# A change to a kernel

A Trainium2 kernel in raw Bass. Each change is traced through the code before it is run; then its result is given, and at the end why.

## The inputs

From the reference program:

~~~python
kernel_name = 'mk_macaron_d1_jaxref_r8_43d6f5'
~~~

The reference program's inputs, by name, type and shape:

~~~text
L0_attn_x: float32 [4, 1024, 256]
L0_attn_w_q: float32 [256, 256]
L0_attn_w_k: float32 [256, 256]
L0_attn_w_v: float32 [256, 256]
L0_attn_w_o: float32 [256, 256]
L0_attn_gate: float32 [1]
L0_attn_memories: float32 [4, 256, 256]
L0_attn_memory_norms: float32 [4, 256]
L0_ffn_w_gate: float32 [1024, 256]
L0_ffn_w_up: float32 [1024, 256]
L0_ffn_w_down: float32 [256, 1024]
~~~

## The kernel

This version passes the check below. Parts that the changes do not touch are left out, as marked.

~~~python
from contextlib import ExitStack
import concourse.bass as bass
from concourse import mybir
F32 = mybir.dt.float32
F32R = mybir.dt.float32r
BF16 = mybir.dt.bfloat16
ALU = mybir.AluOpType
ACT = mybir.ActivationFunctionType
AX = mybir.AxisListType
P = 128
B, S, D, F = 4, 1024, 256, 1024
HEADS, HD, MEM = 16, 16, 4
TOK = B * S
TILES = TOK // P
CT = 4
CW = CT * P
CHUNKS = TILES // CT
DK = D // P
FK = F // P
LN_EPS, MEM_EPS = 1e-5, 1e-6
SCALE = float(HD) ** -0.5
GROUPS, GH = 4, 4
BT = S // P
PARTS = 6 * HD
ROWS = PARTS + 3
VW = 2 * HD
# ... lines 27 to 33 left out
class Tally:
    def __init__(self, sem, credit=0, step=1):
        self.sem, self.credit, self.step = sem, credit, step
    def after(self, i):
        return (i + (self.credit + 1)) * self.step
    def give(self, eng):
        if self.credit:
            eng.sem_inc(self.sem, self.credit * self.step)
def quads():
    out = []
    for qc, kbs in enumerate(((0, 1, 2, 3), (4, 0, 5, 1, 6, 2, 7, 3))):
# ... lines 45 to 48 left out
QUADS = quads()
NQ = len(QUADS)
FIRST_QUAD, LAST_QUAD = (0, CT), (CT - 1, NQ - 1)
# ... lines 52 to 67 left out
def after_groups(b, g, k):
    return (b + 1, g + k - GROUPS) if g + k >= GROUPS else (b, g + k)
RING = 3
# ... lines 71 to 73 left out
BEGIN = (7, 9, NQ)
PE_COL, PE_DIAG, DVE_UNIT, ACT_COL, ACT_STEP, POOL_MASK, HOP = 0.42, 280, 690, 0.84, 170, 350, 60
def timeline(next1, next2):
    walk1 = [(1, u) for u in range(NU0, NU)] * next1 + [(2, u) for u in range(NU0)] * next2
    walk2 = []
    for i in range(1, NQ + next1):
# ... lines 80 to 88 stand in the diff
    width = sum(w for _, _, w, _ in QUADS)
    out, units, dealt, walked = [], 0, 0, 0
    all1 = len(walk1) * CW
    t = dve = act = pool = o_free = 0
    ring = [900, 900, 1500]
    read, probs = [900, 1800], {0: 2500}
    while walk2 or units < len(walk1):
        ready = ring[-RING]
        if walk2:
            step = walk2[0]
            if step[0] == "scores2":
# ... lines 100 to 107 stand in the diff
                ready = 1e9
        early = walk2 and next2 and (dealt * width > all1 * (walked + LEAD)
                                     or len(walk2) > 1 and len(walk1) - units <= KEEP)
        if units < len(walk1) and not early and (not walk2 or ring[-RING] <= t or ready > ring[-RING]):
            ahead, u = walk1[units]
            t = max(t, ring[-RING]) + CW * PE_COL + (PE_DIAG if UNITS[u][5] == 3 else 0)
            dve = max(dve, t + HOP) + DVE_UNIT
            ring.append(dve + HOP)
            out.append(("scores1", ahead, u))
            units, dealt = units + 1, dealt + CW
            if units == min(NU - NU0 + RING, len(walk1)):
                walk2.insert(0, ("maxrows", 1, 1))
# ... lines 120 to 123 left out
        if step[0] == "scores2":
            _, _, w, diag = QUADS[step[1] % NQ]
            t += 2 * w * PE_COL
            walked += w / 2
            act = max(act, t + HOP) + 2 * w * ACT_COL + ACT_STEP
            read[step[2]] = probs[step[1]] = act + HOP
            if diag:
                pool = max(pool, act + HOP) + POOL_MASK
                probs[step[1]] = pool + HOP
        elif step[0] == "pv":
            t += 4 * QUADS[step[1]][2] * PE_COL + 60
            if step[1] in LAST_QUAD:
                act = max(act, t + HOP) + CW * ACT_COL + ACT_STEP
# ... lines 137 to 146 stand in the diff
            ring.append(dve + HOP)
    return out
LEAD = 100
# ... lines 150 to 156 stand in the diff
        out.append([])
        for step, *a in steps:
            ringed = step in RING_STEPS
            out[-1].append((step, a, n if ringed else None))
            n += ringed
    return out
def turns(last):
    return numbered([timeline(not last or g + 1 < GROUPS, not last or g + 2 < GROUPS) for g in range(GROUPS)], 0)
def count(turn_list):
    return sum(n is not None for steps in turn_list for _, _, n in steps)
PER_BATCH = count(turns(False))
_START = ([("scores1", 0, u) for u in range(NU0 + RING)] + [("maxrows", 0, 0)]
          + [("scores1", 0, u) for u in range(NU0 + RING, NU)] + [("scores1", 1, u) for u in range(RING)]
# ... lines 170 to 172 left out
def ring_bank(n):
    return (n if n >= 0 else n + PER_BATCH) % RING
def ring_before(n):
    return next(k for k in range(n - 1, n - 2 * RING, -1) if ring_bank(k) == ring_bank(n))
def build(nc, x, wg, wu, wd, wq, wk, wv, wo, memT, norms, gate, out):
    ctx = ExitStack()
    with ctx:
        def sem(name):
            return ctx.enter_context(nc.semaphore(name))
        def sb(name, shape, dt=F32, where=ctx):
            return where.enter_context(nc.sbuf_tensor(name, shape, dt))
        def pair(name, shape, where=ctx):
            return sb(name + "_h", shape, F32R, where), sb(name + "_l", shape, F32R, where)
        def first(n):
            return isinstance(n, int) and n == 0
        def is_last(c):
            return isinstance(c, int) and c == CHUNKS - 1
        q_parts = nc.dram_tensor("q_parts", [3, D, TOK], BF16, kind="Internal").ap()
# ... lines 191 to 197 stand in the diff
        wos = pair("wo", [P, DK, D])
        ident = sb("ident", [P, P])
        ident_b = sb("ident_b", [P, P], BF16)
        ones_b = sb("ones_b", [P, GH * S // P], BF16)
        mean_w = sb("mean_w", [P, P])
        xT = pair("xT", [P, DK, CW])
# ... lines 204 to 207 left out
        gate_sb = sb("gate_sb", [P, 1])
        gate_e = sb("gate_e", [P, 1])
        gate_d = sb("gate_d", [P, 1])
        g_mem = sb("g_mem", [P, 1])
# ... lines 212 to 218 stand in the diff
            wqs, wks, wvs = (pair(n, [P, DK, D], att) for n in ("wq", "wk", "wv"))
            with ExitStack() as r:
                wqkvo_raw = sb("wqkvo_raw", [P, 4, DK, D], F32, r)
                memT_raw = sb("memT_raw", [P, MEM, DK, D], F32, r)
# ... lines 223 to 226 left out
            sig = pair("sig", [P, DK, S], att)
            xTp = pair("xTp", [P, DK, CW], att)
            elu = sb("elu", [P, DK, CW], F32, att)
            rest = sb("rest", [P, 2, CW], F32, att)
            part = [sb(f"part_{n}", [P, 2, CW], BF16, att) for n in "hml"]
# ... lines 232 to 246 left out
            coef = sb("coef", [P, BT, MEM], F32, att)
            silu = sb("silu", [P, 2, CW], F32, att)
            gT = pair("gT", [P, FK, CW], att)
        with ExitStack() as r:
            Q, K, Vg = ([None] * GROUPS for _ in range(3))
            def slot(g):
                Q[g] = sb(f"Q{g}", [P, 2, GH, CW], BF16, r)
                K[g] = sb(f"K{g}", [P, GH, S], BF16, r)
# ... lines 255 to 271 stand in the diff
            return big[i // 2][:, (i % 2) * CW:(i % 2 + 1) * CW]
        x0_in, x1_in, xr_in = sem("x0_in"), sem("x1_in"), sem("xr_in")
        w_in = {n: sem(f"{n}_in") for n in ("wd", "wqkvo", "memT", "small")}
        up_in = {n: [sem(f"{n}{i}_in") for i in range(UP)] for n in ("wg", "wu")}
# ... lines 276 to 278 left out
        class Ln:
            def __init__(self, tag, xT):
# ... lines 281 to 285 left out
                self.xh_done, self.xl_done = sem("xh_done" + tag), sem("xl_done" + tag)
        ln_f, ln_p = Ln("_f", xT), Ln("_p", xTp)
        class Ffn:
            def __init__(self, tag):
                self.second = tag == "2"
                self.g_ready, self.u_ready = Tally(sem("g_ready" + tag)), Tally(sem("u_ready" + tag))
                self.silu_done = Tally(sem("silu_done" + tag), 2)
                self.mul_done = Tally(sem("mul_done" + tag), 2)
                self.hi_done = Tally(sem("hi_done" + tag))
                self.lo_done = Tally(sem("lo_done" + tag), 2)
                self.gated = gated2 if self.second else silu
                self.d_ready = Tally(sem("d_ready" + tag), 1)
# ... lines 298 to 304 stand in the diff
                return c * (2 * CT) + (CT if is_last(c) else 2 * CT)
            def proj_at(self, c):
                return 0 if first(c) else c * (2 * CT) - CT
        ffn1, ffn2 = Ffn("1"), Ffn("2")
        sp_hi, sp_lo, mwo_ready = sem("sp_hi"), sem("sp_lo"), Tally(sem("mwo_ready"))
        mwo_hi, mwo_lo = sem("mwo_hi"), Tally(sem("mwo_lo"), 2)
        gate_step = sem("gate_step")
        va_ones = sem("va_ones")
        qk_ready = Tally(sem("qk_ready"))
        ph_done, rest_done = Tally(sem("ph_done")), Tally(sem("rest_done"), 4)
        pm_done, pl_done = Tally(sem("pm_done")), Tally(sem("pl_done"), 4)
        part_out = [Tally(sem(f"part_out{o}"), 1, 48) for o in range(2)]
        min_done, qe_done = Tally(sem("min_done")), Tally(sem("qe_done"))
        sf_done, sh_done, sl_done = Tally(sem("sf_done"), 2), Tally(sem("sh_done")), Tally(sem("sl_done"), 2)
        v_ready, v_free = Tally(sem("v_ready")), Tally(sem("v_free"))
        va_out = [Tally(sem(f"va_out{t}"), 1, 16) for t in range(CT)]
        raw_ready, raw_step = Tally(sem("raw_ready")), sem("raw_step")
        rawT_done, raw_turned = Tally(sem("rawT_done")), Tally(sem("raw_turned"))
        rel_ready, rexp_done, rmax_done = Tally(sem("rel_ready")), Tally(sem("rexp_done")), Tally(sem("rmax_done"))
        am_ready, am_done = Tally(sem("am_ready")), Tally(sem("am_done"), 2)
        am_step = sem("am_step")
        stack_in = [Tally(sem(f"stack_in{g}"), 0, 16 * 19) for g in range(GROUPS)]
        k_ones = [sem(f"k_ones{g}") for g in range(GROUPS)]
        ones_ok, ones_out = sem("ones_ok"), sem("ones_out")
        s_ready, ring_free = Tally(sem("s_ready")), Tally(sem("ring_free"))
        slots_ok, mx_done = sem("slots_ok"), Tally(sem("mx_done"))
        st_ready, p_done = Tally(sem("st_ready")), Tally(sem("p_done"), 2)
        masked, pv_done = Tally(sem("masked")), Tally(sem("pv_done"), 2)
        mT_ready = Tally(sem("mT_ready"), 1)
# ... lines 334 to 342 stand in the diff
            if not first(n):
                dve.wait_ge(ln.mv_done, n * CT)
                dve.wait_ge(ln.ve_done, n)
                apart(dve)
# ... lines 347 to 352 left out
        def pool_rstd(pool, ln, n):
            pool.wait_ge(ln.mv_done, n * CT + CT)
            if not first(n):
# ... lines 356 to 362 left out
        def dve_norm(dve, ln, n, chunk):
# ... lines 364 to 366 left out
            for t in range(CT):
                dve.tensor_scalar(xn[:, t, :], X[:, chunk * CT + t, :], ln.mv[:, t, 0:1], ln.rstd[:, t:t + 1],
                                  ALU.subtract, ALU.mult).then_inc(ln.xn_done, 1)
        def pe_xT(pe, ln, n, at):
            pe.wait_ge(ln.xn_done, n * CT + CT)
            if not first(n):
                pe.wait_ge(ln.xl_done, n * DK)
            for k in range(DK):
                for t in range(CT):
                    last = pe.transpose(at[k][:, t * P:(t + 1) * P], xn[:, t, k * P:(k + 1) * P], ident[:, :])
                last.then_inc(ln.xTr_done, 1)
        def act_xT(act, ln, n, at):
            for k in range(DK):
                act.wait_ge(ln.xTr_done, n * DK + (k + 1))
                act.activation(ln.xT[0][:, k, :], at[k][:, :], ACT.Copy).then_inc(ln.xh_done, 1)
        def dve_xT(dve, ln, n, at):
            for k in range(DK):
                dve.wait_ge(ln.xh_done, n * DK + (k + 1))
                dve.tensor_tensor(ln.xT[1][:, k, :], at[k][:, :], ln.xT[0][:, k, :].bitcast(F32),
                                  ALU.subtract).then_inc(ln.xl_done, 1)
        def products(pe, dst, w, x_, wi, xi, nk):
            n = 0
            for k in range(nk):
                for a, b in ((0, 0), (0, 1), (1, 0)):
                    last = pe.matmul(dst, wi(w[a], k), xi(x_[b], k), start=n == 0, stop=n == 3 * nk - 1)
                    n += 1
            return last
        def pe_up(pe, f, c, j):
            i = c * FK + j
            for w, dst, ready, free in ((wgs, half(j % 2), f.g_ready, f.silu_done),
                                        (wus, half(2 + j % 2), f.u_ready, f.mul_done)):
                pe.wait_ge(free.sem, free.after(i - 2))
                products(pe, dst, w, xT, lambda a, k: a[:, k, j * P:(j + 1) * P],
                         lambda a, k: a[:, k, :], DK).then_inc(ready.sem, 1)
# ... lines 401 to 408 stand in the diff
                    pe.wait_ge(f.lo_done.sem, f.lo_done.after(c * FK + j))
                for n, (a, b) in enumerate(((0, 0), (0, 1), (1, 0))):
                    last = pe.matmul(dst, gT[a][:, j, t * P:(t + 1) * P], wds[b][:, j, :],
                                     start=j == 0 and n == 0, stop=j == FK - 1 and n == 2)
            last.then_inc(f.d_ready.sem, 1)
        def pe_ffn_down(pe, f, c, t):
            pe.wait_ge(f.x_done.sem, f.x_done.after(f.down_at(c) + t - 2))
# ... lines 416 to 431 stand in the diff
                pe.wait_ge(f.x_done.sem, f.x_done.after(f.proj_at(c) + t - 2))
                pe.wait_ge(f.ol.sem, f.ol.after(c * DK + (DK - 1)))
                products(pe, dst, oT, wos, lambda a, k: a[:, k, t * P:(t + 1) * P],
                         lambda a, k: a[:, k, :], DK).then_inc(f.d_ready.sem, 1)
        def pe_ffn(pe, f, c, n_next):
            pe_ffn_up(pe, f, c, n_next is not None)
            if n_next is not None:
                pe_proj(pe, f, c + 1)
            for t in range(CT):
                if n_next is not None and t == CT - 1:
                    pe_xT(pe, ln_f, n_next, bank)
# ... lines 443 to 449 left out
        def act_hi(act, f, c, j):
# ... lines 451 to 453 left out
            act.activation(gT[0][:, j, :], f.gated[:, j % 2, :], ACT.Copy).then_inc(f.hi_done.sem, 1)
        def act_ffn(act, f, c, n_next):
            for j in range(FK):
# ... lines 457 to 459 left out
                if n_next is not None and j == 4:
                    act_proj(act, f, c + 1)
            act_hi(act, f, c, FK - 1)
            if n_next is not None:
# ... lines 464 to 475 stand in the diff
                dve.wait_ge(f.d_ready.sem, f.d_ready.after(i0 + t))
                dve.scalar_tensor_tensor(X[:, chunk * CT + t, :], proj_bank(chunk, t)[:, 0:D], scale,
                                         X[:, chunk * CT + t, :], ALU.mult, ALU.add).then_inc(f.x_done.sem, 1)
        def dve_mul(dve, f, c, j):
# ... lines 480 to 482 left out
            dve.wait_ge(f.lo_done.sem, f.lo_done.after(i - 2))
            dve.tensor_tensor(f.gated[:, j % 2, :], silu[:, j % 2, :], half(2 + j % 2),
                              ALU.mult).then_inc(f.mul_done.sem, 1)
# ... lines 486 to 491 stand in the diff
                dve_residual(dve, f, next_chunk, f.proj_at(c + 1), 1.0)
                dve.wait_ge(f.x_done.sem, f.x_done.after(f.proj_at(c + 1) + (CT - 1)))
                dve_stats(dve, ln_f, n_next, next_chunk)
                dve_down(dve, f, c, (0, 1))
                dve_norm(dve, ln_f, n_next, next_chunk)
                dve_down(dve, f, c, (2,))
                dve_xT(dve, ln_f, n_next, bank)
# ... lines 499 to 501 left out
        def dve_down(dve, f, c, ts):
            for t in ts:
                i = f.down_at(c) + t
                dve.wait_ge(f.d_ready.sem, f.d_ready.after(i))
                dve.scalar_tensor_tensor(X[:, c * CT + t, :], bank[2 + t % 2][:, 0:D], 0.5,
                                         X[:, c * CT + t, :], ALU.mult, ALU.add).then_inc(f.x_done.sem, 1)
# ... lines 508 to 540 left out
        ring_at = [bank[0], bank[1], bank[3]]
        def ring_done(b, n):
            return ring_free.after(b * PER_BATCH + (n + len(START)))
        def max_rows(eng, b, g, i):
            G = b * GROUPS + g
            for s, done in enumerate((mh_done, mm_done, ml_done)):
                eng.wait_ge(done.sem, done.after(2 * G + i))
                dst = Q[g][PARTS + s:PARTS + s + 1, i, :, :].rearrange("o h (t q) -> o (h t) q", q=P)
                eng.dma_start(dst, mx_part[s][:, i, :]).then_inc(mrow_in[i].sem, 16)
        block = ctx.enter_context(nc.Block())
        @block.sync
        def _(sp):
# ... lines 553 to 573 left out
            def project_chunk(k):
                b, cc = k // 2, k % 2
                def parts(o, which=(0, 1, 2)):
                    dst = q_parts if o < DK else k_parts
                    for s in which:
                        done = (ph_done, pm_done, pl_done)[s]
                        sp.wait_ge(done.sem, done.after(k * 4 + o))
                        sp.dma_start(dst[s, (o % DK) * P:(o % DK + 1) * P, b * S + cc * CW:b * S + (cc + 1) * CW],
                                     part[s][:, o % 2, :]).then_inc(part_out[o % 2].sem, 16)
# ... lines 583 to 604 left out
            def load(b, g):
# ... lines 606 to 609 left out
                for i in range(6):
                    rows = slice(i * HD, (i + 1) * HD)
                    for qc in range(2):
                        sp.dma_start(Q[g][rows, qc, :, :], rows_of(q_parts, Q_ROWS[i], qc * CW, CW)).then_inc(done, 16)
                    sp.dma_start(K[g][rows, :, :], rows_of(k_parts, K_ROWS[i], 0, S)).then_inc(done, 16)
# ... lines 615 to 629 left out
                sp.wait_ge(t.sem, t.after(CHUNKS - 1))
            sp.wait_ge(sl_done.sem, sl_done.after(DK * CHUNKS - 1))
            sp.wait_ge(raw_turned.sem, raw_turned.after(CHUNKS - 1))
            load(0, 1)
# ... lines 634 to 678 stand in the diff
                                 X[:, bass.ds(c * CT, CT), :]).then_inc(ffn2.stored, 16)
            with sp.Fori(0, B - 1) as b:
                ffn2_pair(b)
            ffn2_pair(B - 1, True)
            sp.wait_ge(ffn2.stored, 16 * CHUNKS)
        @block.gpsimd
        def _(pool):
            pool.memset(neg_half[:, :], -0.5).then_inc(consts, 1)
            pool.memset(ident[:, :], 0.0).then_inc(ident_ok, 1)
            pool.memset(mean_w[:, :], 1.0 / S).then_inc(consts, 1)
# ... lines 689 to 693 left out
            pool.tensor_copy(ident_b[:, :], ident[:, :]).then_inc(consts, 1)
# ... lines 695 to 708 left out
            for c in range(CHUNKS):
# ... lines 710 to 712 left out
                for j in range(FK):
                    pool_lo(pool, ffn1, c, j)
                    if k == 0 and j == 4:
                        pool.wait_ge(mwo_ready.sem, mwo_ready.after(DK * MEM - 1))
                        pool.memset(va[:, :, :, HD:VW], 1.0).then_inc(va_ones, 1)
# ... lines 718 to 732 left out
            pool.affine_select(out=mask[:, :, :], in_=mask[:, :, :], compare_op=ALU.is_ge, fill=MASKED, base=0,
                               pattern=[[0, GH], [-1, P]], channel_multiplier=1).then_inc(mask_ok, 1)
# ... lines 735 to 741 left out
            def core_maxrows(b, g, i, done):
                m = 2 * (b * GROUPS + g) + i
                pool.wait_ge(ring_free.sem, done)
                pool.wait_ge(mrow_in[i].sem, mrow_in[i].after(b * GROUPS + (g - 1)))
# ... lines 746 to 750 left out
            def causal(G, i, pair):
                if QUADS[i % NQ][3]:
                    pool.wait_ge(p_done.sem, p_done.after((G * NQ + i) * 2 + pair))
# ... lines 754 to 758 left out
            def core_turn(b, last=False):
                plan = turns(last)
                for g in range(GROUPS):
                    G = b * GROUPS + g
# ... lines 763 to 780 left out
        def _(act):
# ... lines 782 to 784 left out
            def up_part(i):
                cols = slice(i * UW, (i + 1) * UW)
                for n, dst, src in (("wg", wgs, wg_raw), ("wu", wus, wu_raw)):
                    act.wait_ge(up_in[n][i], 16)
                    act.activation(dst[0][:, :, cols], src[:, :, cols], ACT.Copy).then_inc(up_hi, 1)
            def weights(j):
                if j < UP - 1:
                    up_part(j + 1)
                if j == 3:
                    act.wait_ge(w_in["wd"], 16)
                    for i in range(2):
                        rows = slice(i * FK // 2, (i + 1) * FK // 2)
                        act.activation(wds[0][:, rows, :], wd_raw[:, rows, :], ACT.Copy).then_inc(wd_hi, 1)
                if j == 4:
                    act.wait_ge(w_in["wqkvo"], 64)
                    act.activation(wos[0][:, :, :], wqkvo_raw[:, 3, :, :], ACT.Copy).then_inc(sp_hi, 1)
                    act.wait_ge(w_in["memT"], 16)
                    act.activation(memTs[0][:, :, :, :], memT_raw[:, :, :, :], ACT.Copy).then_inc(sp_hi, 1)
                if j >= 5:
                    act.activation((wqs, wks, wvs)[j - 5][0][:, :, :], wqkvo_raw[:, j - 5, :, :],
                                   ACT.Copy).then_inc(sp_hi, 1)
                if j == 7:
                    act.wait_ge(w_in["small"], 32)
                    act.activation(nrm[0][:, :, :], nrm_raw[:, :, :], ACT.Copy).then_inc(sp_hi, 1)
            def memories_wo(j):
                for i in (2 * j, 2 * j + 1):
                    act.wait_ge(mwo_ready.sem, mwo_ready.after(i))
                    act.activation(mwo[0][:, i // MEM, (i % MEM) * D:(i % MEM + 1) * D], main_bank[i % 2][:, 0:D],
                                   ACT.Copy).then_inc(mwo_hi, 1)
            def high(k, o):
                act.wait_ge(qk_ready.sem, qk_ready.after(k * 4 + o))
                act.wait_ge(part_out[o % 2].sem, part_out[o % 2].after(k * 2 + o // 2 - 1))
                act.activation(part[0][:, o % 2, :], qk_bank(k, o), ACT.Copy).then_inc(ph_done.sem, 1)
            def middle(k, o):
                act.wait_ge(rest_done.sem, rest_done.after(k * 4 + o))
                act.activation(part[1][:, o % 2, :], rest[:, o % 2, :], ACT.Copy).then_inc(pm_done.sem, 1)
# ... lines 821 to 823 left out
            def sig_hi(k, o):
                if k == LAST:
                    act.wait_ge(am_ready.sem, am_ready.after(((B - 2) * BT + BT - 1) * 2 + 1))
                act.wait_ge(sf_done.sem, sf_done.after(k * DK + o))
                act.activation(sig[0][:, o, k % 2 * CW:(k % 2 + 1) * CW], elu[:, o, :],
                               ACT.Copy).then_inc(sh_done.sem, 1)
# ... lines 830 to 843 left out
            def values(k, ts):
                for t in ts:
# ... lines 846 to 852 left out
                    act.activation(va[:, t % VA, :, 0:HD], v_bank(k, t).rearrange("p (h e) -> p h e", h=HEADS),
                                   ACT.Copy).then_inc(v_free.sem, 1)
# ... lines 855 to 905 left out
            def exps(G, i, pair):
                w = QUADS[i % NQ][2]
                if pair == 0:
                    act.wait_ge(pv_done.sem, pv_done.after(G * NQ + i - 2))
                act.wait_ge(st_ready.sem, st_ready.after((G * NQ + i) * 2 + pair))
# ... lines 911 to 913 left out
            def core_turn(b, last=False):
                plan = turns(last)
                for g in range(GROUPS):
                    G = b * GROUPS + g
                    for step, a, n in plan[g]:
                        if step == "scores2":
                            exps(G, *a)
                        elif step == "begin" and a[0] == 0:
                            act_proj(act, ffn2, 0)
                        elif step == "begin" and a[0] == 2:
                            act_xT(act, ln_f, CHUNKS, bank)
# ... lines 925 to 931 stand in the diff
            act.wait_ge(am_done.sem, am_done.after(2 * B * BT - 1))
            exps(0, 0, 0)
            exps(0, 0, 1)
            for b in range(B):
                core_turn(b, b == B - 1)
            act.preload_act_table(ACT.Silu)
            with act.Fori(0, CHUNKS - 1) as c:
                act_ffn(act, ffn2, c, c + (CHUNKS + 1))
            act_ffn(act, ffn2, CHUNKS - 1, None)
        @block.vector
        def _(dve):
            for f in (ffn1, ffn2):
# ... lines 944 to 951 left out
            def weights(j):
                if j < UP - 1:
                    up_part(j + 1)
                if j == 3:
                    for i in range(2):
                        rows = slice(i * FK // 2, (i + 1) * FK // 2)
# ... lines 958 to 982 left out
            def gates():
# ... lines 984 to 986 left out
                dve.reciprocal(g_mem[:, :], gate_d[:, :]).then_inc(gate_step, 1)
                dve.wait_ge(gate_step, 3)
                dve.tensor_scalar(g_loc[:, :], g_mem[:, :], -1.0, 1.0, ALU.mult, ALU.add).then_inc(gate_step, 1)
# ... lines 990 to 992 left out
            def residual_stats(c, t):
                dve.wait_ge(ffn1.d_ready.sem, ffn1.d_ready.after(c * CT + t))
                tile = X[:, c * CT + t, :]
                dve.scalar_tensor_tensor(tile, down_bank(t), 0.5, tile, ALU.mult, ALU.add).then_inc(ffn1.x_done.sem, 1)
# ... lines 997 to 1003 left out
            def project_norm(k):
                if k < LAST:
                    dve.wait_ge(ln_f.xTr_done, (k + 2) * DK)
# ... lines 1007 to 1028 left out
            def raw_clip(k):
# ... lines 1030 to 1034 left out
                if k % 2:
                    dve.wait_ge(raw_step, at + 4)
                    dve.reciprocal(rinv[:, :, :], rawc[:, :, :]).then_inc(raw_step, 1)
            def raw_sums(k):
# ... lines 1039 to 1043 left out
                dve.tensor_scalar(sums_d[:, :], ident[0:MEM, 0:MEM], total[:, 0:1], None,
                                  ALU.mult).then_inc(raw_step, 1)
# ... lines 1046 to 1050 left out
            def memory_weights(b):
                dve.wait_ge(rexp_done.sem, rexp_done.after(b))
                dve.reciprocal(rnorm[:, :], rsum[:, :]).then_inc(raw_step, 1)
                dve.wait_ge(raw_step, b * RAW + 7)
                dve.tensor_scalar(wmem[:, :], rexp[:, :], rnorm[:, 0:1], g_mem[:, 0:1], ALU.mult,
                                  ALU.mult).then_inc(raw_step, 1)
                dve.wait_ge(raw_step, b * RAW + 8)
                dve.tensor_tensor(coef[:, :, :], rinv[:, :, :], wmem[:, :].unsqueeze(1).broadcast_to([P, BT, MEM]),
                                  ALU.mult).then_inc(raw_step, 1)
                dve.wait_ge(raw_step, b * RAW + 9)
            def memory_add(b, t):
                at = mem_bank(b, t)
                for m in range(MEM):
                    if m % 2 == 0:
                        dve.wait_ge(am_ready.sem, am_ready.after((b * BT + t) * 2 + m // 2))
                    tile = X[:, b * BT + t, :]
                    last = dve.scalar_tensor_tensor(tile, at[m // 2][:, m % 2 * D:(m % 2 + 1) * D],
                                                    coef[:, t, m:m + 1], tile, ALU.mult, ALU.add)
                    if m % 2:
                        last.then_inc(am_done.sem, 1)
                        if m < MEM - 1:
                            dve.wait_ge(am_done.sem, am_done.after((b * BT + t) * 2))
                    else:
                        last.then_inc(am_step, 1)
                        dve.wait_ge(am_step, (b * BT + t) * 2 + (m // 2 + 1))
# ... lines 1076 to 1120 left out
            def row_max(b, g, u, n, done):
                G = b * GROUPS + g
# ... lines 1123 to 1125 left out
                dve.wait_ge(s_ready.sem, s_ready.after(G * NU + u))
                dve.tensor_reduce(part_mx[:, g % 2, col:col + (nh - 1) * CT + 1:CT, slot], s, AX.X,
                                  ALU.max).then_inc(ring_free.sem, 1)
                if u in (NU0 - 1, NU - 1):
                    i = int(u == NU - 1)
                    dve.wait_ge(ring_free.sem, done)
                    if not first(G) and not first(G - 1):
                        dve.wait_ge(mT_ready.sem, mT_ready.after(2 * (G - 2) + i))
                    cols = slice(i * MX, (i + 1) * MX)
                    dve.tensor_reduce(rmx[:, g % 2, cols], part_mx[:, g % 2, cols, :], AX.X,
                                      ALU.max).then_inc(mx_done.sem, 1)
            def core_maxrows(b, g, i, n):
                m = 2 * (b * GROUPS + g) + i
                s = ring_at[ring_bank(n)][0:MX, 0:P]
                dve.wait_ge(mrow_in[i].sem, mrow_in[i].after(b * GROUPS + (g - 1)))
                dve.wait_ge(mT_ready.sem, mT_ready.after(m))
                apart(dve)
                dve.tensor_scalar(mx_part[0][:, i, :], s, -1.0, None, ALU.mult).then_inc(mh_done.sem, 1)
# ... lines 1144 to 1162 stand in the diff
                    for step, a, n in plan[g]:
                        if step == "scores1":
# ... lines 1165 to 1174 stand in the diff
                                dve.wait_ge(ffn2.x_done.sem, ffn2.x_done.after(CT - 1))
                                dve_stats(dve, ln_f, CHUNKS, 0)
                                dve_norm(dve, ln_f, CHUNKS, 0)
                            else:
                                dve_xT(dve, ln_f, CHUNKS, bank)
            def start(steps):
                for step, a, n in steps:
                    if step == "scores1":
                        row_max(0, *a, n, ring_done(0, n))
# ... lines 1184 to 1214 left out
        def _(pe):
# ... lines 1216 to 1233 left out
            def queries(k):
                pe.wait_ge(ln_p.xl_done, (k + 1) * DK)
# ... lines 1236 to 1247 left out
            def norms_T(k):
                pe.wait_ge(rest_done.sem, rest_done.after(k * 4 + 2))
                pe.wait_ge(sl_done.sem, sl_done.after(k * DK + 1))
                products(pe, raw_bank(k)[0:MEM, :], nrm, sig, lambda a, kk: a[:, kk, :],
                         lambda a, kk: a[:, kk, k % 2 * CW:(k % 2 + 1) * CW], DK).then_inc(raw_ready.sem, 1)
# ... lines 1253 to 1263 left out
            def memory_tile(b, t):
                at = mem_bank(b, t)
                for hf in range(2):
                    products(pe, at[hf], sig, mwo, lambda a, k: a[:, k, t * P:(t + 1) * P],
                             lambda a, k: a[:, k, hf * CW:(hf + 1) * CW], DK).then_inc(am_ready.sem, 1)
            def added(b, t):
                pe.wait_ge(am_done.sem, am_done.after((b * BT + t) * 2 + 1))
            pe_xT(pe, ln_f, 0, bank)
            for c in range(CHUNKS):
                k = c - 1
                pe.wait_ge(ln_f.xl_done, (c + 1) * DK)
# ... lines 1275 to 1322 left out
                for t in range(CT):
# ... lines 1324 to 1329 left out
                    if k >= 0 and t == 1:
                        if c < LAST:
                            pe.wait_ge(ln_f.xl_done, (c + 2) * DK)
# ... lines 1333 to 1335 left out
            def tail(start):
# ... lines 1337 to 1360 left out
                for t in range(BT):
                    if t == 1:
                        pe.wait_ge(raw_step, B * RAW - 3)
                    elif t > 1:
                        added(B - 1, t - 2)
                    memory_tile(B - 1, t)
# ... lines 1367 to 1373 stand in the diff
                return ring_at[ring_bank(n)]
            def scores1(b, g, u, s):
                qt, h0, nh, kt, nk, _ = UNITS[u]
                if u == 0:
# ... lines 1378 to 1382 left out
                for j in range(nh):
                    last = pe.matmul(s[:, j * nk * P:(j + 1) * nk * P],
# ... lines 1385 to 1387 left out
                last.then_inc(s_ready.sem, 1)
            def scores2(b, g, i, pair):
                n = ((b * GROUPS + g) * NQ + i) * 2 + pair
                b, g = after_groups(b, g, i // NQ)
                qc, kb, w, _ = QUADS[i % NQ]
                G = b * GROUPS + g
                if i % NQ == 0 and pair == 0:
                    pe.wait_ge(k_ones[g], 16)
                if i % NQ in FIRST_QUAD and pair == 0:
                    pe.wait_ge(mrow_in[qc].sem, mrow_in[qc].after(G))
                pe.wait_ge(p_done.sem, p_done.after(n - 2))
                for j in range(2):
                    h = 2 * pair + j
                    last = pe.matmul(big[pair][:, j * CW:j * CW + w], K[g][0:ROWS, h, kb * P:(kb + 1) * P],
                                     Q[g][0:ROWS, qc, h, CW - w:CW], start=True, stop=True)
                last.then_inc(st_ready.sem, 1)
            def pv(b, g, i):
                qc, kb, w, diag = QUADS[i]
                G = b * GROUPS + g
                if i in FIRST_QUAD:
                    pe.wait_ge(o_out.sem, o_out.after(2 * G + qc - 1))
                if diag:
                    pe.wait_ge(masked.sem, masked.after((G * NDIAG + DIAG[i]) * 2 + 1))
                else:
                    pe.wait_ge(p_done.sem, p_done.after((G * NQ + i) * 2 + 1))
                for h in range(GH):
                    last = pe.matmul(bank[2][h * VW:(h + 1) * VW, CW - w:CW], Vg[g][:, kb, h * VW:(h + 1) * VW],
                                     PT[:, (i % 2) * GH + h, 0:w], start=i in FIRST_QUAD, stop=i in LAST_QUAD)
                last.then_inc(pv_done.sem, 1)
# ... lines 1417 to 1427 stand in the diff
                    for step, a, n in plan[g]:
                        if step == "scores1":
                            s = next_bank(b, n)
                            scores1(*after_groups(b, g, a[0]), a[1], s)
                        elif step == "scores2":
                            scores2(b, g, *a)
                        elif step == "pv":
                            pv(b, g, a[0])
# ... lines 1436 to 1452 stand in the diff
                for step, a, n in steps:
                    s = next_bank(0, n)
                    if step == "scores1":
                        scores1(0, *a, s)
# ... lines 1457 to 1459 left out
            pe.wait_ge(am_done.sem, am_done.after(2 * B * BT - 1))
            start(START[(4 + BT) * EARLY:])
            scores2(0, 0, 0, 0)
            scores2(0, 0, 0, 1)
# ... lines 1464 to 1469 stand in the diff
            pe.wait_ge(ln_f.xl_done, 2 * CHUNKS * DK)
            pe_ffn(pe, ffn2, CHUNKS - 1, None)
_INS = ("x", "wg", "wu", "wd", "wq", "wk", "wv", "wo", "memT", "norms", "gate")
def kernel(L0_attn_x, L0_attn_w_q, L0_attn_w_k, L0_attn_w_v, L0_attn_w_o, L0_attn_gate, L0_attn_memories,
# ... lines 1474 to 1493 left out
    for name in _INS:
        a = np.ascontiguousarray(data[name])
        arrays["in_" + name] = a
        args.append(nc.dram_tensor("in_" + name, a.shape, mybir.dt.from_np(a.dtype), kind="ExternalInput").ap())
    args.append(nc.dram_tensor("out_0", (TOK, D), F32, kind="ExternalOutput").ap())
# ... lines 1499 to 1501 left out
~~~

## The check

Each version is built for the chip and then run in the instruction-level simulator with its race detector on. The run must end, and the outputs must be finite and agree with the reference within bounds. A version can fail by a data race, a semaphore race, a deadlock, NaN or inf, wrong values, a read of memory that it has not written, or a refusal by the build. The simulator fills memory that was never written with NaN and refuses most reads of bytes that still belong to an earlier tile. The race detector takes semaphore waits and drains, with what follows from them, as order. Queue order serves between TensorE's matmuls and transposes, except in the row-tile case below; on another engine it does not order a compute instruction's write after an earlier compute instruction's read, whatever the distance. It also counts as data races, when nothing orders them, two engines on one PSUM bank and 32-partition quadrant, reads included; two matmuls from different row tiles of one tiling mode into one bank and quadrant; and two Pool instructions in which different Q7 cores both read or both write the same 16 partitions, the cores being counted from each operand's start partition. A wait on an engine's compute instruction covers its earlier compute instructions. Most reads of SBUF or PSUM bytes last written under another tensor's name are refused, padding included.

## Change 1, to the kernel above

~~~diff
--- before.py
+++ after.py
@@ -80,9 +80,7 @@
         walk2 += [("scores2", i, 0), ("scores2", i, 1), ("pv", i - 1)]
         if i == MAX0 and next1:
             walk2.append(("maxrows", 1, 0))
-        if i == LAST_QUAD[0] + 2:
-            walk2.append(("outT", 0))
-    walk2 += [("pv", NQ - 1)] * (not next1) + [("outT", 1)]
+    walk2 += [("pv", NQ - 1)] * (not next1)
     if not next1:
         for phase, quad in enumerate(BEGIN):
             walk2.insert(walk2.index(("scores2", quad, 0)) if quad < NQ else -1, ("begin", phase))
@@ -100,8 +98,6 @@
                 ready = read[step[2]]
             elif step[0] == "pv":
                 ready = max(probs[step[1]], o_free if step[1] in FIRST_QUAD else 0)
-            elif step[0] == "outT":
-                ready = max(o_free, ring[-RING])
             elif step[0] == "begin":
                 ready = t
             elif units < RING:
@@ -137,10 +133,6 @@
                 o_free = act + HOP
         elif step[0] == "begin":
             t += 1000
-        elif step[0] == "outT":
-            t += CW * PE_COL * 2
-            dve = max(dve, t + HOP) + 600
-            ring.append(dve + HOP)
         else:
             t += P * PE_COL
             dve = max(dve, t + 500) + 200
@@ -150,7 +142,7 @@
 MAX0 = 3
 BEGIN = (7, 9, NQ)
 KEEP = 2
-RING_STEPS = ("scores1", "maxrows", "outT")
+RING_STEPS = ("scores1", "maxrows")
 def numbered(groups, n):
     out = []
     for steps in groups:
@@ -191,7 +183,7 @@
         k_parts = nc.dram_tensor("k_parts", [3, D, TOK], BF16, kind="Internal").ap()
         v_dram = nc.dram_tensor("v_groups", [B, GROUPS, P, BT, GH * VW], F32, kind="Internal").ap()
         ones_dram = nc.dram_tensor("ones_rows", [ROWS - PARTS, GH * S], BF16, kind="Internal").ap()
-        o_dram = nc.dram_tensor("o_groups", [B, GROUPS, P, BT, GH * HD], F32, kind="Internal").ap()
+        o_dram = nc.dram_tensor("o_groups", [B, GROUPS, GH, 2, HD, S], F32, kind="Internal").ap()
         X = sb("X", [P, TILES, D])
         wgs, wus = pair("wg", [P, DK, F]), pair("wu", [P, DK, F])
         wds = pair("wd", [P, FK, D])
@@ -212,7 +204,7 @@
         g_loc = sb("g_loc", [P, 1])
         with ExitStack() as r:
             oT = pair("oT", [P, DK, CW], r)
-            o_in = sb("o_in", [P, CT, GROUPS, GH * HD], F32, r)
+            o_in = sb("o_in", [P, 2, DK, CW], F32, r)
             gated2 = sb("gated2", [P, 2, CW], F32, r)
         with ExitStack() as att:
             mwo = pair("mwo", [P, DK, MEM * D], att)
@@ -255,17 +247,15 @@
                 Vg[g] = sb(f"Vg{g}", [P, BT, GH * VW], F32, r)
             for g in (2, 3):
                 slot(g)
-            Lg = sb("Lg", [P, 2, BT, GH * HD], F32, r)
+            Osb = sb("Osb", [P, 2, CW], F32, r)
             slot(1)
             PT = sb("PT", [P, 2 * GH, CW], F32, r)
-            Osb = sb("Osb", [P, 2, CW], F32, r)
             slot(0)
             mask = sb("mask", [P, GH, P], BF16, r)
             part_mx = sb("part_mx", [P, 2, 2 * MX, SLOTS], F32, r)
             rmx = sb("rmx", [P, 2, 2 * MX], F32, r)
             mx_rest = sb("mx_rest", [CT * GH, 2, P], F32, r)
             mx_part = [sb(f"mx_{n}", [CT * GH, 2, P], BF16, r) for n in "hml"]
-            rden = sb("rden", [P, 2, CT * GH], F32, r)
         big = [ctx.enter_context(nc.psum_tensor(f"big{i}", [P, 2 * CW], F32)) for i in range(2)]
         bank = [ctx.enter_context(nc.psum_tensor(f"bank{i}", [P, CW], F32)) for i in range(4)]
         def half(i):
@@ -298,7 +288,7 @@
                 self.x_done = Tally(sem("x_done" + tag), 2)
                 if self.second:
                     self.o_in = Tally(sem("o_in_done"), 0, 16)
-                    self.oTr = Tally(sem("oTr"))
+                    self.o_div = Tally(sem("o_div"))
                     self.oh, self.ol = Tally(sem("oh")), Tally(sem("ol"))
                     self.stored = sem("out_stored")
             def down_at(self, c):
@@ -334,9 +324,8 @@
         mh_done = Tally(sem("mh_done"))
         mm_done, ml_done = Tally(sem("mm_done")), Tally(sem("ml_done"))
         mrow_in = [Tally(sem(f"mrow_in{i}"), 1, 16 * 3) for i in range(2)]
-        o_out, oT_ready = Tally(sem("o_out"), 1), Tally(sem("oT_ready"), 2)
-        rden_done = Tally(sem("rden_done"))
-        L_out = [Tally(sem(f"L_out{r}"), 1, 16) for r in range(2)]
+        o_out = Tally(sem("o_out"), 1)
+        O_out = [Tally(sem(f"O_out{qc}"), 1, 16) for qc in range(2)]
         def apart(eng):
             eng.nop(nofuse=True)
         def dve_stats(dve, ln, n, chunk):
@@ -401,8 +390,6 @@
         def pe_ffn_up(pe, f, c, more):
             for j in range(FK):
                 pe_up(pe, f, c, j)
-                if more and j == 3:
-                    pe_proj_T(pe, f, c + 1)
         def pe_down(pe, f, c, t, dst):
             for j in range(FK):
                 if t == 0:
@@ -416,16 +403,6 @@
             pe_down(pe, f, c, t, bank[2 + t % 2][:, 0:D])
         def proj_bank(c, t):
             return bank[(0 if t % 2 else 3) if first(c) else 2 + t % 2]
-        def pe_proj_T(pe, f, c):
-            if not first(c):
-                pe.wait_ge(ring_free.sem, ring_done(B - 1, count(turns(True)) - 1))
-            pe.wait_ge(f.o_in.sem, f.o_in.after(c * GROUPS + (GROUPS - 1)))
-            pe.wait_ge(ln_f.xl_done, (c + CHUNKS) * DK)
-            for k in range(DK):
-                for t in range(CT):
-                    last = pe.transpose(bank[k][:, t * P:(t + 1) * P],
-                                        o_in[:, t, 2 * k:2 * k + 2, :].rearrange("p g e -> p (g e)"), ident[:, :])
-                last.then_inc(f.oTr.sem, 1)
         def pe_proj(pe, f, c):
             for t in range(CT):
                 dst = proj_bank(c, t)[:, 0:D]
@@ -464,12 +441,17 @@
                 act_xT(act, ln_f, n_next, bank)
         def act_proj(act, f, c):
             for k in range(DK):
-                act.wait_ge(f.oTr.sem, f.oTr.after(c * DK + k))
-                act.activation(oT[0][:, k, :], bank[k][:, :], ACT.Copy).then_inc(f.oh.sem, 1)
+                act.wait_ge(f.o_div.sem, f.o_div.after(c * DK + k))
+                act.activation(oT[0][:, k, :], o_in[:, 0, k, :], ACT.Copy).then_inc(f.oh.sem, 1)
+        def dve_proj_div(dve, f, c):
+            dve.wait_ge(f.o_in.sem, f.o_in.after(c * 2 * GROUPS + (2 * GROUPS - 1)))
+            for k in range(DK):
+                dve.scalar_tensor_tensor(o_in[:, 0, k, :], o_in[:, 0, k, :], g_loc[:, 0:1], o_in[:, 1, k, :],
+                                         ALU.mult, ALU.divide).then_inc(f.o_div.sem, 1)
         def dve_proj_lo(dve, f, c):
             for k in range(DK):
                 dve.wait_ge(f.oh.sem, f.oh.after(c * DK + k))
-                dve.tensor_tensor(oT[1][:, k, :], bank[k][:, :], oT[0][:, k, :].bitcast(F32),
+                dve.tensor_tensor(oT[1][:, k, :], o_in[:, 0, k, :], oT[0][:, k, :].bitcast(F32),
                                   ALU.subtract).then_inc(f.ol.sem, 1)
         def dve_residual(dve, f, chunk, i0, scale):
             for t in range(CT):
@@ -486,6 +468,8 @@
         def dve_ffn(dve, f, c, n_next, next_chunk):
             for j in range(FK):
                 dve_mul(dve, f, c, j)
+                if n_next is not None and j == 2:
+                    dve_proj_div(dve, f, c + 1)
                 if n_next is not None and j == 4:
                     dve_proj_lo(dve, f, c + 1)
             if n_next is not None:
@@ -634,45 +618,54 @@
             ones_rows(1)
             mrow_in[0].give(sp)
             mrow_in[1].give(sp)
-            for t in L_out:
+            for t in O_out:
                 t.give(sp)
             def load_o(b, cc):
                 for g in range(GROUPS):
-                    sp.dma_start(o_in[:, :, g, :], o_dram[b, g, :, cc * CT:(cc + 1) * CT, :]).then_inc(ffn2.o_in.sem, 16)
+                    rows = slice(g % 2 * GH * HD, (g % 2 + 1) * GH * HD)
+                    for part in range(2):
+                        sp.dma_start(o_in[rows, part, g // 2, :].rearrange("(h e) q -> h e q", h=GH),
+                                     o_dram[b, g, :, part, :, cc * CW:(cc + 1) * CW]).then_inc(ffn2.o_in.sem, 16)
+            def store_o(G, qc):
+                sp.wait_ge(o_out.sem, o_out.after(2 * G + qc))
+                sp.dma_start(o_dram[G // GROUPS, G % GROUPS, :, :, :, qc * CW:(qc + 1) * CW].rearrange(
+                    "h r e q -> (h r e) q"), Osb[:, qc, :]).then_inc(O_out[qc].sem, 16)
             def core_turn(b, last=False):
                 plan = turns(last)
                 for g in range(GROUPS):
                     G = b * GROUPS + g
+                    if G:
+                        store_o(G - 1, 1)
                     if not (last and g > 0):
                         if not first(G):
                             sp.wait_ge(pv_done.sem, pv_done.after(G * NQ - 1))
                         load(*after_groups(b, g, 3))
                     if not (last and g == GROUPS - 1):
                         max_rows(sp, *after_groups(b, g, 1), 0)
-                        max_rows(sp, *after_groups(b, g, 1), 1)
-                    if last and g == GROUPS - 1:
-                        for t in L_out:
-                            sp.wait_ge(t.sem, t.after(2 * (B - 1) - 1))
+                    else:
+                        for t in O_out:
+                            sp.wait_ge(t.sem, t.after(GROUPS - 1))
                         sp.wait_ge(pv_done.sem, pv_done.after((B * GROUPS - 1) * NQ - 1))
                         load_o(0, 0)
-                    outs = [n for step, a, n in plan[g] if step == "outT"]
-                    sp.wait_ge(ring_free.sem, ring_done(b, outs[-1]))
-                    sp.dma_start(o_dram[b, g, :, :, :], Lg[:, g % 2, :, :]).then_inc(L_out[g % 2].sem, 16)
+                    store_o(G, 0)
+                    if not (last and g == GROUPS - 1):
+                        max_rows(sp, *after_groups(b, g, 1), 1)
             sp.wait_ge(am_done.sem, am_done.after(2 * B * BT - 1))
             load(0, 2)
             ones_rows(2)
             ones_rows(3)
             for b in range(B):
                 core_turn(b, b == B - 1)
-            for t in L_out:
-                sp.wait_ge(t.sem, t.after(2 * B - 1))
-            sp.wait_ge(ffn2.oTr.sem, ffn2.oTr.after(DK - 1))
+            store_o(B * GROUPS - 1, 1)
+            sp.wait_ge(ffn2.ol.sem, ffn2.ol.after(DK - 1))
             load_o(0, 1)
+            for t in O_out:
+                sp.wait_ge(t.sem, t.after(B * GROUPS - 1))
             def ffn2_pair(b, last=False):
                 for cc in range(2):
                     c = b * 2 + cc
                     if not last:
-                        sp.wait_ge(ffn2.oTr.sem, ffn2.oTr.after((c + 1) * DK + (DK - 1)))
+                        sp.wait_ge(ffn2.ol.sem, ffn2.ol.after((c + 1) * DK + (DK - 1)))
                         load_o(b + 1, cc)
                     sp.wait_ge(ffn2.x_done.sem, ffn2.x_done.after(ffn2.down_at(c) + (CT - 1)))
                     sp.dma_start(out_v[:, bass.ds(c * CT, CT), :],
@@ -925,7 +918,7 @@
                         elif step == "pv" and a[0] in LAST_QUAD:
                             qc = LAST_QUAD.index(a[0])
                             act.wait_ge(pv_done.sem, pv_done.after(G * NQ + a[0]))
-                            act.wait_ge(oT_ready.sem, oT_ready.after(2 * G + qc - 2))
+                            act.wait_ge(O_out[qc].sem, O_out[qc].after(G - 1))
                             act.activation(Osb[:, qc, :], bank[2][:, :], ACT.Copy).then_inc(o_out.sem, 1)
             max_rows(act, 0, 0, 0)
             max_rows(act, 0, 0, 1)
@@ -1144,19 +1137,6 @@
                 dve.wait_ge(mh_done.sem, mh_done.after(m))
                 dve.scalar_tensor_tensor(mx_rest[:, i, :], s, -1.0, mx_part[0][:, i, :], ALU.mult,
                                          ALU.subtract).then_inc(ring_free.sem, 1)
-            def heads_out(b, g, qc, n):
-                G = b * GROUPS + g
-                i = 2 * G + qc
-                o = ring_at[ring_bank(n)][:, :].rearrange("p (x e) -> p x e", e=VW)
-                dve.wait_ge(oT_ready.sem, oT_ready.after(i))
-                dve.reciprocal(rden[:, qc, :], o[:, :, HD]).then_inc(rden_done.sem, 1)
-                dve.wait_ge(rden_done.sem, rden_done.after(i))
-                if qc == 0:
-                    dve.wait_ge(L_out[g % 2].sem, L_out[g % 2].after(b * 2 + (g // 2 - 1)))
-                dve.scalar_tensor_tensor(
-                    Lg[:, g % 2, qc * CT:(qc + 1) * CT, :].rearrange("p t (h e) -> p (t h) e", e=HD),
-                    o[:, :, 0:HD], g_loc[:, 0:1], rden[:, qc, :].unsqueeze(2).broadcast_to([P, CT * GH, HD]),
-                    ALU.mult, ALU.mult).then_inc(ring_free.sem, 1)
             def core_turn(b, last=False):
                 plan = turns(last)
                 for g in range(GROUPS):
@@ -1165,10 +1145,9 @@
                             row_max(*after_groups(b, g, a[0]), a[1], n, ring_done(b, n))
                         elif step == "maxrows":
                             core_maxrows(*after_groups(b, g, a[0]), a[1], n)
-                        elif step == "outT":
-                            heads_out(b, g, a[0], n)
                         elif step == "begin":
                             if a[0] == 0:
+                                dve_proj_div(dve, ffn2, 0)
                                 dve_proj_lo(dve, ffn2, 0)
                             elif a[0] == 1:
                                 dve_residual(dve, ffn2, 0, 0, 1.0)
@@ -1367,7 +1346,6 @@
                     start(START[(4 + t) * EARLY:(5 + t) * EARLY])
             pv_done.give(pe)
             mT_ready.give(pe)
-            oT_ready.give(pe)
             def next_bank(b, n):
                 if ring_before(n) >= -len(START):
                     pe.wait_ge(ring_free.sem, ring_done(b, ring_before(n)))
@@ -1417,11 +1395,6 @@
             def core_maxrows(b, g, i, s):
                 pe.wait_ge(mx_done.sem, mx_done.after(2 * (b * GROUPS + g) + i))
                 pe.transpose(s[0:MX, 0:P], rmx[:, g % 2, i * MX:(i + 1) * MX], ident[:, :]).then_inc(mT_ready.sem, 1)
-            def core_outT(b, g, qc, s):
-                pe.wait_ge(o_out.sem, o_out.after(2 * (b * GROUPS + g) + qc))
-                for t in range(CT):
-                    last = pe.transpose(s[:, t * P:(t + 1) * P], Osb[:, qc, t * P:(t + 1) * P], ident[:, :])
-                last.then_inc(oT_ready.sem, 1)
             def core_turn(b, last=False):
                 plan = turns(last)
                 for g in range(GROUPS):
@@ -1436,17 +1409,11 @@
                         elif step == "maxrows":
                             s = next_bank(b, n)
                             core_maxrows(*after_groups(b, g, a[0]), a[1], s)
-                        elif step == "outT":
-                            s = next_bank(b, n)
-                            core_outT(b, g, a[0], s)
-                            outs = n
                         elif step == "begin":
-                            if a[0] == 0:
-                                pe.wait_ge(ring_free.sem, ring_done(b, outs))
-                                pe_proj_T(pe, ffn2, 0)
-                            elif a[0] == 1:
+                            if a[0] == 1:
+                                pe.wait_ge(ring_free.sem, ring_done(b, count(plan) - 1))
                                 pe_proj(pe, ffn2, 0)
-                            else:
+                            elif a[0] == 2:
                                 pe_xT(pe, ln_f, CHUNKS, bank)
                                 pe.wait_ge(ln_f.xl_done, (CHUNKS + 1) * DK)
             def start(steps):
@@ -1464,6 +1431,7 @@
             for b in range(B):
                 core_turn(b, b == B - 1)
             pe.wait_ge(p_done.sem, p_done.after(2 * B * GROUPS * NQ - 1))
+            pe.wait_ge(o_out.sem, o_out.after(2 * B * GROUPS - 1))
             with pe.Fori(0, CHUNKS - 1) as c:
                 pe.wait_ge(ln_f.xl_done, c * DK + (CHUNKS + 1) * DK)
                 pe_ffn(pe, ffn2, c, c + (CHUNKS + 1))
~~~

### Trace

1. The hunks in order.
- `timeline` (three hunks) and `RING_STEPS`: "outT" leaves the schedule, so ring numbering and PER_BATCH change; begin phase 2 is still inserted at -1.
- `o_dram` becomes [B, GROUPS, GH, 2, HD, S]; `o_in` becomes [P, 2, DK, CW].
- `Lg` and `rden` go; `Osb` moves into Lg's place; slot 0 moves down.
- Semaphores: `oTr`, `oT_ready`, `rden_done`, `L_out` go; `o_div`, `O_out` come.
- `pe_proj_T` goes; `act_proj`, `dve_proj_lo` read `o_in`; `dve_proj_div` is new.
- SP: new `load_o`, `store_o`, a reordered `core_turn`, waits on `ol`.
- ACT's copy into Osb waits on `O_out`; DVE loses `heads_out`; PE loses `core_outT`, gets a ring wait at begin 1 and a final wait on `o_out`.

2. Layout of values. PV writes `bank[2][h * VW:(h + 1) * VW, ...]`, so partition 32h+r*16+e holds the numerator for r=0 and, since `va[:, :, :, HD:VW]` is 1.0, the denominator for r=1. `store_o` sends partitions as (h r e), strides 32768, 16384 and 1024 elements, which merge to 128 rows of step 1024. `load_o` puts group g at rows (g%2)*64+h*16+e, index g//2, so k*128+row is g*64+h*16+e, the old feature order. The division is (num*g_loc)/den, the old num*g_loc*(1/den). The values agree.

3. Space. A slot is Q 8 KiB + K 8 + Vg 4 = 20 KiB. The first scope is oT 8 + o_in 8 + gated2 4 = 20 KiB, exactly slot 2. So within slot 2 o_in lies on K2 only. `load_o(0, 0)` waits `pv_done.after(15*NQ - 1)`, the last PV of G=14 (g=2), and PE's matmuls complete in program order, so K2 reads are over. The eight loads write 64 rows x 2 parts x 2 indices x 512 columns, all of o_in under its own name. Osb (4 KiB) replaces Lg at 40..44 KiB; the attention scope puts mwo at 0..16, the three weight pairs to 28, sig to 44. Osb therefore lies on the low sig half, read last by the memory tiles, and ACT waits `am_done` for all of them before `exps(0, 0, 0)`. In the FFN nothing at 40..44 is written, so the last store may still read Osb there. Slot 0 moves from 84 to 80 KiB; what lay there lies partly in omitted lines.

4. O_out counts. Credit 1, step 16. ACT for G waits `after(G - 1)` = (G+1)*16: the credit plus G stores. For G=0 the credit is enough; for G=15 it is 256 = 16+15*16. The final wait is (15+2)*16 = 272 = 16+256. Could two stores share one semaphore in flight? Store G waits for o_out of G, whose copy waited for store G-1, so only one is in flight per qc. The wait `after(GROUPS - 1)` = 80 covers batch 0's four stores before its load.

5. o_in counts. Eight DMAs of 16 per chunk; the wait is (8c+8)*16, 128 for chunk 0 and 1024 for chunk 7. The next load is issued after `ol` of the current chunk. `ol` follows `oh`, which follows ACT's read, and DVE's reads of both parts are earlier, so the overwrite is ordered. Pair b loads chunks 2b+2 and 2b+3 after `ol` of the chunk before each; DVE needs them at j == 2 of the next chunk. There is no cycle.

6. Can ACT overwrite oT while PE still projects? The old `oTr` ordered this. Now `act_proj(c + 1)` stands at j == 4 of chunk c, after ACT has consumed PE's up products of chunk c, which PE issues after `pe_proj(c)`. The printed `pe_up` increments g_ready; ACT's wait line is omitted, but Silu cannot be traced without it. For chunk 0, o_div follows the DMA that followed G=14's PV, so Q2 is free.

7. Begin phases. In the last group both next flags are 0, so no ring steps remain there. `insert(-1, ("begin", 2))` now lands before ("pv", 11), not after it. Does that stall? PE waits xl_done, needing ACT's and DVE's xT, which stand at the same begin step on their queues; none waits for PV 11, and exps of quad 11 come before. Then PV 11 writes bank 2, untouched by `pe_xT` (banks 0, 1). At begin 1 PE waits `ring_done(b, count(plan) - 1)`, the last ring step of groups 0 to 2, before writing banks 3 and 0. This closes.

8. End of the core. `o_out.after(31)` is 33 = credit + 32 copies, so ACT has left bank 2 before the down products write it. The scores' big banks are covered by p_done.

9. SP order. `store_o(G - 1, 1)` waits for PV 11 of G-1, which is in the previous turn; nothing in that turn needs a later SP step. `max_rows(..., 1)` now waits behind o_out of quad 3; its consumer is quad 4 of the next group. scores2 quad 12 at the end of a turn needs only max_rows 0, sent earlier. No cycle.

10. Ring numbering. Per batch eight ring steps go, so PER_BATCH changes by -8, that is 1 mod 3, and the negative START numbers get other banks. `ring_before` searches five numbers back, enough for any remainder (worst distance 5). The first START writes need waits on earlier users of the bank; those lines (1337 to 1360, 1449 to 1452) are omitted, so this stays a small open risk.

11. Legality of the division. `scalar_tensor_tensor` has both inputs in SBUF from partition 0, fp32, scalar g_loc [P,1]; in-place equal access. DVE's later read of o_in waits `oh`, which waited `o_div`. No same-engine hazard remains.

12. The DMA destination. `o_in[rows, part, g // 2, :].rearrange("(h e) q -> h e q", h=GH)` has dim 1 (e) stepping one whole partition. The Trainium skill's DMA page warns that a non-leading SBUF dim stepping partitions builds and runs but is mis-addressed on the chip, because the partition comes from dim 0 only. On the chip only rows h*16 would be right. Does the check see it? Its SBUF page says that flat partition*row+element indexing reads such a step as a move to another partition; under that reading the 64 rows are exactly right. The (h e) split is also one uniform partition step, 4x16 rows adjacent. Whether the simulator follows the flat reading or the chip's is not shown. If it followed the chip, e=1 would step a row's bytes (8192) along the partition into other tensors, and the failure would be foreign or unwritten bytes.

13. Weighing. Counts, the other overlays, begin order and SP order close. Three matters stay open: the partition-stepping destination (chip hazard, correct under flat indexing), START's shifted banks and what lay at slot 0's new place. The riskiest new access is the o_in load over K2 and over the previous chunk, closed by `pv_done.after((B * GROUPS - 1) * NQ - 1)` and the `ffn2.ol` waits. The forecast is that the version passes, with the destination pattern as the likeliest way to be wrong.

Verdict before the run: it passes the check (chance of passing: 62 in 100).

### Result

The version was refused by the build.

~~~text
AssertionError: Cannot rearrange SBTensorHandle or PSumTensorHandle across different partitions
  line 535, in build: @block.sync
  line 658, in _: core_turn(b, b == B - 1)
  line 649, in core_turn: load_o(0, 0)
  line 627, in load_o: sp.dma_start(o_in[rows, part, g // 2, :].rearrange("(h e) q -> h e q", h=GH),
~~~

## Trying a fix

Step 12 flagged this destination but left the check's answer open: the build refuses line 627's `"(h e) q -> h e q"` split of 64 partitions. Per-head loads need no split; moving both parts together makes HEADS = 16 DMAs per chunk, so DVE's `o_in` wait must count 16.

~~~diff
--- before.py
+++ after.py
@@ -445,5 +445,5 @@
                 act.activation(oT[0][:, k, :], o_in[:, 0, k, :], ACT.Copy).then_inc(f.oh.sem, 1)
         def dve_proj_div(dve, f, c):
-            dve.wait_ge(f.o_in.sem, f.o_in.after(c * 2 * GROUPS + (2 * GROUPS - 1)))
+            dve.wait_ge(f.o_in.sem, f.o_in.after(c * HEADS + (HEADS - 1)))
             for k in range(DK):
                 dve.scalar_tensor_tensor(o_in[:, 0, k, :], o_in[:, 0, k, :], g_loc[:, 0:1], o_in[:, 1, k, :],
@@ -623,8 +623,9 @@
             def load_o(b, cc):
                 for g in range(GROUPS):
-                    rows = slice(g % 2 * GH * HD, (g % 2 + 1) * GH * HD)
-                    for part in range(2):
-                        sp.dma_start(o_in[rows, part, g // 2, :].rearrange("(h e) q -> h e q", h=GH),
-                                     o_dram[b, g, :, part, :, cc * CW:(cc + 1) * CW]).then_inc(ffn2.o_in.sem, 16)
+                    for h in range(GH):
+                        row = (g % 2 * GH + h) * HD
+                        sp.dma_start(o_in[row:row + HD, :, g // 2, :],
+                                     o_dram[b, g, h, :, :, cc * CW:(cc + 1) * CW].rearrange(
+                                         "r e q -> e r q")).then_inc(ffn2.o_in.sem, 16)
             def store_o(G, qc):
                 sp.wait_ge(o_out.sem, o_out.after(2 * G + qc))
~~~

Each load now takes 16 whole partitions, both sides [16, 2, 512], and only the DRAM side is permuted. Sixteen DMAs raise `o_in` by 256 per chunk, matching `after(c * HEADS + (HEADS - 1))`, 2048 at chunk 7. The build stopped in the first queue, so faults on the others may have been hidden. START's shifted banks and slot 0's move rest on omitted lines; passing is still somewhat more likely than not. Chance of passing: 63 in 100.

The patched version was refused by the build.

~~~text
DOES NOT COMPILE: (TensorScalarPtr: I-7533)Source Kernel "kernel:"File "kernel.py",line 449 [INTERNAL_ERROR] [NCC_IXCG864] ISA check failed
 6# 0x000055870E3E759B in bin/walrus_driver
[cut]
~~~

### A second try, on top of the first

The first fault is gone: `load_o` builds, and a fault it hid now shows. Code generation fails the ISA check on a TensorScalarPtr at line 449; its stack is cut and names no operand. Counting from the hunk that starts at 441, line 449 is `dve.scalar_tensor_tensor` in `dve_proj_div`. Its fp32 operands and [P, 1] scalar resemble accepted uses; what stands out is `ALU.divide`, so that operation is the likely cause, and step 11 passed over it. The repair must form num * g_loc / den from accepted operations. The deleted `heads_out` used `reciprocal`, then `ALU.mult, ALU.mult`. Inverting `o_in` part 1 in place keeps the division after the load, but DVE then needs a wait between the two, hence `o_rec`.

~~~diff
--- before.py
+++ after.py
@@ -289,5 +289,5 @@
                 if self.second:
                     self.o_in = Tally(sem("o_in_done"), 0, 16)
-                    self.o_div = Tally(sem("o_div"))
+                    self.o_div, self.o_rec = Tally(sem("o_div")), Tally(sem("o_rec"))
                     self.oh, self.ol = Tally(sem("oh")), Tally(sem("ol"))
                     self.stored = sem("out_stored")
@@ -446,7 +446,9 @@
         def dve_proj_div(dve, f, c):
             dve.wait_ge(f.o_in.sem, f.o_in.after(c * HEADS + (HEADS - 1)))
+            dve.reciprocal(o_in[:, 1, :, :], o_in[:, 1, :, :]).then_inc(f.o_rec.sem, 1)
+            dve.wait_ge(f.o_rec.sem, f.o_rec.after(c))
             for k in range(DK):
                 dve.scalar_tensor_tensor(o_in[:, 0, k, :], o_in[:, 0, k, :], g_loc[:, 0:1], o_in[:, 1, k, :],
-                                         ALU.mult, ALU.divide).then_inc(f.o_div.sem, 1)
+                                         ALU.mult, ALU.mult).then_inc(f.o_div.sem, 1)
         def dve_proj_lo(dve, f, c):
             for k in range(DK):
~~~

Both operations and the scalar pointer were accepted in `heads_out`, so the ISA check should pass. `o_rec` rises once per chunk and `after(c)` is c + 1, so DVE waits only on itself; the next load still follows `ol`, which DVE raises after these reads. One semaphore is added where the change removed more than it added. The simulator has yet to run: START's banks and slot 0's new place, both resting on omitted lines, remain the main risks. Chance of passing: 66 in 100.

The patched version passed the check.

The pass confirms that both refusals are gone. In the refused instruction itself the second patch altered only `ALU.divide`, so that guess stands for the build; the patched version was not run on a chip. The patch cures both faults. It gives up the single-instruction division, adding a DVE reciprocal and wait per chunk. The tries' START and slot 0 risks rested on left-out lines and did not show.

## Why change 1 failed

Two rules decide. By the builder's own assert, in raw Bass a `rearrange` of an SBUF or PSUM tensor (an SBTensorHandle or PSumTensorHandle) may not split its partitions. The Trainium skill's DMA page gives a reason to avoid such a split in a DMA: an SBUF-side pattern takes its partition from dim 0 only, and such blocking belongs in separate DMAs or on the DRAM side. Before the change the load wrote `o_in[:, :, g, :]`, with all partitions left whole in dim 0.

The second rule is the ISA check's: legal operand memory, partitions and dtypes do not make every ALU operation legal in an instruction. Here a scalar-pointer instruction with `ALU.mult, ALU.divide` was refused, and the same operands with `ALU.mult, ALU.mult` passed. Before the change `heads_out` took a reciprocal first and then only multiplied, with `rden_done` between the two.

On a chip. The build refuses this version, so no program exists and nothing reaches a chip.

The trace in hindsight. Step 12 went wrong. It quoted the very `rearrange` and the DMA page's warning, then treated the line as a question of which bytes the simulator would address, and step 13 forecast a pass. It assumed that the builder makes the view at all. The printed line and that warning were enough to reject the pattern, though not to foresee the refusal: the page says such patterns build, and here the builder's own assert refused the rearrange.

Step 2 is also affected: its "The values agree" assumed that the load lands as flat indexing says.

Step 11 declared the division legal after checking memory, start partition and dtype, but never asked whether `ALU.divide` is allowed in `scalar_tensor_tensor`. The second refusal shows that it is not in this form, and the patched version multiplies by a reciprocal instead.

Two slips did not decide the outcome. Step 3 gives the eight loads "64 rows x 2 parts x 2 indices", but all of `o_in` is 128 rows, 64 for each value of `g % 2`. Step 10 calls lines 1449 to 1452 omitted; they stand in the diff, and the lines left out in `start` are 1457 and 1458.

To carry over. When an SBUF or PSUM tensor gains a new view, check that its partitions, all of them or a slice, stay one dimension, dim 0; a split such as "(h e) q -> h e q" on partitions is refused by the builder here, and in a DMA the blocking belongs in separate DMAs or on the DRAM side. When an instruction gains a new ALU operation, check the operation as well as its operands.
